# A change to a kernel

A Trainium2 kernel in raw Bass. Each change is traced through the code before it is run; then its result is given, and at the end why.

## The inputs

From the reference program:

~~~python
kernel_name = 'mk_prb_d1_jaxref_r8_05ca56'
~~~

The reference program's inputs, by name, type and shape:

~~~text
L0_attn_x: float32 [16, 256, 128]
L0_attn_conv_w: float32 [128, 1, 4]
L0_attn_conv_b: float32 [128]
L0_attn_W_r: float32 [128, 128]
L0_attn_b_r: float32 [128]
L0_attn_W_i: float32 [128, 128]
L0_attn_b_i: float32 [128]
L0_attn_log_a: float32 [128]
L0_attn_W_out: float32 [128, 128]
L0_attn_gamma: float32 [128]
L0_ffn_Wr: float32 [128, 8]
L0_ffn_W1: float32 [8, 128, 512]
L0_ffn_W2: float32 [8, 512, 128]
~~~

## The kernel

This version passes the check below. Parts that the changes do not touch are left out, as marked.

~~~python
from contextlib import ExitStack
import concourse.bass as bass
from concourse import mybir
F32 = mybir.dt.float32
I32 = mybir.dt.int32
F16 = mybir.dt.float16
F32R = mybir.dt.float32r
ALU = mybir.AluOpType
ACT = mybir.ActivationFunctionType
AX_X = mybir.AxisListType.X
P = 128
B, L, D = 16, 256, 128
T = B * L
E, F = 8, 512
CAP = T // E
C = 4
TC = T // C
SC = TC // L
NH = 8
HT = T // NH
NT = T // P
NP = 2
PT = NT // NP
KF = F // P
WW = F + KF * D
ST = CAP // P
NS = E * ST
TAPS = 4
RUN = 4
LN_EPS = 1e-5
RMS_EPS = 1e-6
LOGA_FLOOR = -20.0
ROUND = 1.5 * 2.0 ** 30
ROUTER = 0
WR_T, WI_T, WO_T = E, E + D, E + 2 * D
CONV_W = E + 3 * D
CONV_B, BIAS_R, BIAS_I, LOG_A = (CONV_W + TAPS + i for i in range(4))
NPAR = LOG_A + 1
def rglru_moe_kernel(nc, x, params, gamma, weights, xn_rows, y_rows, out):
    x_rows = x.rearrange("b l d -> (b l) d")
    out_rows = out.rearrange("b l d -> (b l) d")
    def tile_rows(dram, t0, nt):
        return dram[t0 * P:(t0 + nt) * P, :].rearrange("(g p i) d -> p g (i d)", p=P, i=RUN)
    def runs(buf, t0, nt):
        return buf[:, t0 * D:(t0 + nt) * D].rearrange("p (g w) -> p g w", w=RUN * D)
    def own_rows(dram, t0, nt):
        return dram[0:T, :].rearrange("(p t) d -> p t d", t=NT)[:, t0:t0 + nt, :]
    def tiles(buf, t0, nt):
        return buf[:, t0 * D:(t0 + nt) * D].rearrange("p (t d) -> p t d", d=D)
    with ExitStack() as ctx:
        def sb(name, shape, dt=F32):
            return ctx.enter_context(nc.sbuf_tensor(name, shape, dt))
        def psum(name):
            return ctx.enter_context(nc.psum_tensor(name, [P, 512], F32))
        def sem(name):
            return ctx.enter_context(nc.semaphore(name))
# ... lines 57 to 64 left out
        xc = sb("xc", [P, T])
        dec = sb("dec", [P, T])
        inp = sb("inp", [P, T])
        sca = sb("sca", [P, T])
        h_sb = sb("h_sb", [P, KF * CAP])
        xc_hi = sb("xc_hi", [P, TC], F32R)
        xc_lo = sb("xc_lo", [P, TC], F32R)
        wog = sb("wog", [P, D])
        wg_hi = sb("wg_hi", [P, 2 * D], F32R)
# ... lines 74 to 96 left out
        nmr = sb("nmr", [P, NT])
        half_b = sb("half_b", [P, 2])
        lna = sb("lna", [P, 8])
        top = sb("top", [P, NT])
# ... lines 101 to 122 left out
        rms = sb("rms", [P, NT])
        values = inp[:, T // 2:T].bitcast(F16).rearrange("p (v t) -> p v t", t=NT)
        zeros = sca[:, 0:TC]
        gathered = xn_tok
        hs = xnT
        ordered = xc
        ybuf = dec
        xT = dec
        bank = [psum(f"bank{i}") for i in range(8)]
        tp = [bank[0], bank[1]]
        conv_bank = [bank[1], bank[3]]
        xn_bank = [bank[4], bank[5], bank[0]]
        centred = bank[7][:, 0:P]
        gate = [bank[4], bank[5]]
        hbank = [bank[0], bank[1], bank[2]]
        xg_bank = bank[3]
# ... lines 139 to 141 left out
        before = [bank[7][:, 0:E * PT], bank[6][:, 2 * E * PT:3 * E * PT]]
        totals = bank[7][:, E * NT:E * NT + E]
        obank = [bank[4], bank[5], bank[7]]
        IN_OBANK = (1, 2, 2, 2, 2, 2, 1, 1)
        FOLDED = {NH - 2: xg_bank, NH - 1: tb}
        SPLIT_K = ((E - 2) * KF + 2) % 3
        def tile_of(e, s):
            if e == E - 1 and s >= 1:
                return hbank[s - 1][:, 0:D]
            if e == E - 2 and s < ST // 2:
                return hbank[SPLIT_K][:, s * D:(s + 1) * D]
            return tb[:, s * D:(s + 1) * D]
        UNITS = ((0, 4), (4, 4), (8, 8), (16, 8), (24, 8))
        NU = len(UNITS)
# ... lines 156 to 181 left out
        xT_act = sem("xT_act")
        xn_tp = sem("xn_tp")
        xnT_done = sem("xnT_done")
        logits_done = sem("logits_done")
        route = sem("route")
        onehot_done = sem("onehot_done")
        run_done = sem("run_done")
        before_done = sem("before_done")
        shift_done = sem("shift_done")
        scaled_done = sem("scaled_done")
        exp_done = sem("exp_done")
        lo_done = sem("lo_done")
        hi_done = sem("hi_done")
        low_done = sem("low_done")
        table_done = sem("table_done")
        dump_done = sem("dump_done")
        idx_done = sem("idx_done")
        any_done = sem("any_done")
        any_in = sem("any_in")
        prob_done = sem("prob_done")
        conv_mm = sem("conv_mm")
        conv_act = sem("conv_act")
        conv_dve = sem("conv_dve")
        wg_hi_done = sem("wg_hi_done")
        wg_lo_done = sem("wg_lo_done")
        xc_hi_done = sem("xc_hi_done")
        xc_lo_done = sem("xc_lo_done")
        gate_mm = sem("gate_mm")
        gate_free = sem("gate_free")
        decay_done = sem("decay_done")
        square_done = sem("square_done")
        clip_done = sem("clip_done")
        scale_done = sem("scale_done")
        gated_done = sem("gated_done")
        input_done = sem("input_done")
        scan_done = sem("scan_done")
        order_done = sem("order_done")
        o_mm = sem("o_mm")
        wog_done = sem("wog_done")
        fold_mm = sem("fold_mm")
        ssq_done = sem("ssq_done")
        rms_std = sem("rms_std")
        rms_done = sem("rms_done")
        attn_done = sem("attn_done")
        sum_done = sem("sum_done")
        gather_in = [sem(f"gather_in{e}") for e in range(E)]
        w_hi_done = sem("w_hi_done")
        w_lo_done = sem("w_lo_done")
        xg_tp = sem("xg_tp")
        xg_done = sem("xg_done")
        xg_lo_done = sem("xg_lo_done")
        h_mm = sem("h_mm")
        h_done = sem("h_done")
        y_mm = sem("y_mm")
        y_done = sem("y_done")
        scattered = sem("scattered")
        y_in = [sem(f"y_in{n}") for n in range(NH)]
        weighed = sem("weighed")
        final_done = sem("final_done")
        stored = sem("stored")
        block = ctx.enter_context(nc.Block())
        POOL_TILES = (2, 3, 6, 7, 10, 11, 14, 15, 18, 19, 22, 23, 26, 27, 30)
        ACT_TILES = (0, 1, 4, 5, 8, 9, 12, 13, 16, 17, 20, 21, 24, 25, 28, 29, 31)
        COUNT_AT = 6
        PE_CONV = 2
        def normalised(eng, n):
            for done, mine in ((norm_act, ACT_TILES), (norm_pool, POOL_TILES)):
                count = sum(t < 4 * (n + 1) for t in mine)
                if count:
                    eng.wait_ge(done, count)
        def transposed(eng, n):
            eng.wait_ge(xT_act, n + 1)
        def convolved(eng, n):
            if n < PE_CONV:
                eng.wait_ge(conv_act, n + 1)
            else:
                eng.wait_ge(conv_dve, TAPS * (n // 2))
        LOW_STARTS = (0, 8, 16, 22, 28)
        PE_AT = {0: "gates1", 1: "gates2", 2: "gates3", 4: "project0", 5: "project2", 6: "project4",
                 7: "project6 fold6 project7 fold7"}
        PE_AFTER = {4: "project1", 5: "project3", 6: "project5"}
        ACT_AT = {0: "decay0 gates1", 1: "gates2", 2: "square2 gates3", 3: "scale0", 4: "order0 order1 scale2",
                  5: "order2 scale3 squares1 order3", 6: "order4 order5 squares3", 7: "squares6 squares7"}
        ACT_AFTER = {0: "lead2 decay1", 1: "lead3 decay2", 2: "lead4 decay3", 3: "lead5 scale1 square3", 4: "lead6 squares0",
                     5: "lead7 squares2", 6: "order6 order7 squares4 squares5"}
        DVE_AT = {0: "gated0 clip0", 1: "gated1", 2: "clip2", 4: "recur2 clip3"}
        DVE_LATE = {0: "taps3 split2", 1: "split3 clip1 gated2", 2: "gated3", 3: "recur0 recur1 gamma0",
                    4: "recur3 recur4 recur5", 5: "rows0 rows1 recur6 recur7", 6: "rows2 rows3", 7: "rows4 rows5 rows6 rows7"}
        DVE_AFTER = {}
        def stages(plan, e, names):
            for word in plan.get(e, "").split():
                stage = word.rstrip("0123456789")
                names[stage](int(word[len(stage):]))
        @block.sync
        def _(sp):
            for u, (t0, nt) in enumerate(UNITS):
                sp.dma_start(runs(x_tok, t0, nt), tile_rows(x_rows, t0, nt)).then_inc(x_in[u], 16)
            sp.wait_ge(x_in[NU - 1], 16)
            def first_weights(e):
                sp.dma_start(w_raw[:, e, :], weights[:, e * WW:(e + 1) * WW]).then_inc(w_in[e], 16)
            first_weights(0)
            for u, (t0, nt) in enumerate(UNITS):
                normalised(sp, (t0 + nt) // 4 - 1)
                sp.dma_start(own_rows(xn_rows, t0, nt), tiles(xn_tok, t0, nt)).then_inc(xn_out, 16)
# ... lines 286 to 289 left out
            for c in range(C):
                sp.dma_start(y_rows[c * TC:(c + 1) * TC, :].rearrange("(p j) d -> p (j d)", p=P),
                             zeros).then_inc(zero_out, 16)
            for e in range(2, E):
# ... lines 294 to 303 left out
        def _(pool):
# ... lines 305 to 330 left out
            def normalise(u):
                t0, nt = UNITS[u]
                pool.wait_ge(nmr_done, u + 1)
                for t in range(t0, t0 + nt):
                    if t in POOL_TILES:
                        g.tensor_scalar(xn_tok[:, t * D:(t + 1) * D], x_tok[:, t * D:(t + 1) * D], rstd[:, t:t + 1],
                                        nmr[:, t:t + 1], ALU.mult, ALU.add).then_inc(norm_pool, 1)
            def number(part):
                v0, v1 = part * P // 4, (part + 1) * P // 4
                g.iota(values[:, v0:v1, :], [[1, P // 4], [0, NT]], base=v0, channel_multiplier=0,
                       **exact).then_inc(valued, 1)
# ... lines 342 to 348 left out
            for k in range(TAPS):
                g.tensor_scalar(diag[:, k, :], ident[:, :], par[:, CONV_W + k:CONV_W + k + 1], 0.0, ALU.mult,
                                ALU.add).then_inc(diag_done, 1)
            normalise(3)
            normalise(4)
            def gather(e):
                if e > 0:
                    pool.wait_ge(xn_tp, e + 1)
                for s in range(e * ST, (e + 1) * ST):
                    g.indirect_dma_start(gathered[:, s * D:(s + 1) * D], None, xn_rows,
                                         bass.IndirectOffsetOnAxis(ap=idx_in[:, s:s + 1], axis=0)
                                         ).then_inc(gather_in[e], 16)
            def scatter(e):
                for s in range(e * ST, (e + 1) * ST):
                    if e == E - 1:
                        pool.wait_ge(y_done, s + 1)
                    elif e == E - 2:
                        pool.wait_ge(y_done, (s // 2 + 1) * 2)
                    else:
                        pool.wait_ge(y_done, ST * (e + 1))
                    g.indirect_dma_start(y_rows, bass.IndirectOffsetOnAxis(ap=idx_out[:, s:s + 1], axis=0),
                                         gathered[:, s * D:(s + 1) * D], None,
                                         bounds_check=T - 1, oob_is_err=False).then_inc(scattered, 16)
# ... lines 372 to 377 left out
            AHEAD = 4
# ... lines 379 to 387 left out
        def _(pe):
# ... lines 389 to 392 left out
            def router(n):
                if n == 0:
                    pe.wait_ge(router_w, 1)
                transposed(pe, n)
                for t in range(4 * n, 4 * n + 4):
                    o = t % PT * E
                    last = mm((bank[6], bank[2])[t // PT][:, o:o + D], xT[:, t * P:(t + 1) * P], w_router[:, :],
                              start=True, stop=True)
                last.then_inc(logits_done, 1)
            def counts(h):
                if h == 0:
# ... lines 404 to 419 left out
            def table_of(h):
                pe.wait_ge(hi_done, h + 1)
                for t in range(h * PT, (h + 1) * PT):
                    if t in LOW_STARTS:
                        pe.wait_ge(low_done, LOW_STARTS.index(t) + 1)
                    last = mm(table, low_eq[:, :, t], hi_val[:, h, :, :, t - h * PT].rearrange("p e s -> p (e s)"),
                              start=(t == 0), stop=(t == NT - 1))
                if h == NP - 1:
                    last.then_inc(table_done, 1)
            def columns_of(n):
                normalised(pe, n)
                if n >= 3:
                    pe.wait_ge(xnT_done, n - 2)
                elif n == 2:
                    transposed(pe, NH - 2)
                for i in range(4):
                    t = 4 * n + i
                    last = nc.tensor.transpose(xn_bank[n % 3][:, i * P:(i + 1) * P],
                                               xn_tok[:, t * D:(t + 1) * D], ident[:, :])
                last.then_inc(xn_tp, 1)
            for n in range(NH):
                for u, (t0, nt) in enumerate(UNITS):
                    if t0 == 4 * n:
                        pe.wait_ge(x_in[u], 16)
                if n >= 2:
                    transposed(pe, n - 2)
                for i in range(4):
                    t = 4 * n + i
                    last = nc.tensor.transpose(tp[n % 2][:, i * P:(i + 1) * P],
                                               x_tok[:, t * D:(t + 1) * D], ident[:, :])
                last.then_inc(tp_done, 1)
                if n == 0:
                    pe.wait_ge(par_in, 16)
                    pe.wait_ge(centre_done, 1)
                    mm(centred, centre[:, :], par[:, ROUTER:ROUTER + D], start=True, stop=True).then_inc(centre_mm, 1)
                if n >= 1:
                    router(n - 1)
                if n == COUNT_AT:
                    counts(0)
            columns_of(0)
            router(NH - 1)
            def conv(n, first, last_tap):
                if n == 0 and first == 0:
                    pe.wait_ge(diag_done, TAPS)
                if first == 0:
                    pe.wait_ge(xnT_done, n + 1)
                    if n == 0:
                        transposed(pe, NH - 1)
                    if n == 1:
                        pe.wait_ge(idx_done, 2)
                cols = slice(n * HT, (n + 1) * HT)
                bnk = conv_bank[n % 2][:, :]
                src = xnT[:, cols].rearrange("d (s l) -> d s l", l=L)
                dst = bnk.rearrange("d (s l) -> d s l", l=L)
                for back in range(first, last_tap):
                    if back == 0:
                        ins = mm(bnk, diag[:, TAPS - 1, :], xnT[:, cols], start=True, stop=False)
                    else:
                        ins = mm(dst[:, :, back:], diag[:, TAPS - 1 - back, :], src[:, :, 0:L - back],
                                 start=False, stop=(back == TAPS - 1))
                if last_tap == TAPS:
                    ins.then_inc(conv_mm, 1)
            def gate_half(c, i):
                n = 4 * c + i
                convolved(pe, 2 * c + i % 2)
                if n >= 2:
                    pe.wait_ge(gate_free, n - 1)
                else:
                    pe.wait_ge(xnT_done, NH)
                if c == 0:
                    w = WR_T if i < 2 else WI_T
                    mm(gate[n % 2][:, :], par[:, w:w + D], xc[:, (i % 2) * HT:(i % 2 + 1) * HT],
                       start=True, stop=True).then_inc(gate_mm, 1)
                    return
                if c == 1:
                    pe.wait_ge(wg_lo_done, 1)
                pe.wait_ge(xc_lo_done, 2 * (c - 1) + i % 2 + 1)
                w = slice(0, D) if i < 2 else slice(D, 2 * D)
                half = slice((i % 2) * HT, (i % 2 + 1) * HT)
                mm(gate[n % 2][:, :], wg_hi[:, w], xc_hi[:, half], start=True, stop=False)
                mm(gate[n % 2][:, :], wg_hi[:, w], xc_lo[:, half], start=False, stop=False)
                mm(gate[n % 2][:, :], wg_lo[:, w], xc_hi[:, half], start=False, stop=True).then_inc(gate_mm, 1)
            def gates(c):
                for i in range(4):
                    gate_half(c, i)
            for n in range(1, 3):
                columns_of(n)
            conv(0, 0, 2)
            counts(1)
            for h in range(NP):
                last = mm(totals, ones[:, :], run[:, h, :, PT - 1], start=(h == 0), stop=(h == NP - 1))
            last.then_inc(before_done, 1)
            table_of(0)
            columns_of(3)
            conv(0, 2, 3)
            table_of(1)
            conv(0, 3, TAPS)
            for n in range(4, NH):
                columns_of(n)
            conv(1, 0, TAPS)
            def turn(e):
                pe.wait_ge(gather_in[e], 16 * ST)
                if e == 0:
                    pe.wait_ge(conv_act, PE_CONV)
                else:
                    pe.wait_ge(xg_lo_done, e)
                for i in range(ST):
                    s = e * ST + i
                    last = nc.tensor.transpose(xg_bank[:, i * P:(i + 1) * P],
                                               gathered[:, s * D:(s + 1) * D], ident[:, :])
                last.then_inc(xg_tp, 1)
            def up(e):
                pe.wait_ge(xg_lo_done, e + 1)
                pe.wait_ge(w_lo_done, e + 1)
                for k in range(KF):
                    n = e * KF + k
                    if n >= 3:
                        pe.wait_ge(h_done, n - 2)
                    if e == E - 1 and n % 3 == SPLIT_K:
                        pe.wait_ge(y_done, ST * (E - 2) + ST // 2)
                    b = hbank[n % 3][:, :]
                    w = slice(k * P, (k + 1) * P)
                    mm(b, w_hi[:, e % 2, w], xg_hi[:, :], start=True, stop=False)
                    mm(b, w_hi[:, e % 2, w], xg_lo[:, :], start=False, stop=False)
                    mm(b, w_lo[:, e % 2, w], xg_hi[:, :], start=False, stop=True).then_inc(h_mm, 1)
            def down(e):
                if e == 0:
                    pe.wait_ge(idx_done, 2)
                else:
                    pe.wait_ge(y_done, ST * e)
                if e == E - 2:
                    pe.wait_ge(h_done, KF * e + 3)
                for s in range(ST):
                    for k in range(KF):
                        if s == 0:
                            pe.wait_ge(h_done, KF * e + k + 1)
                        last = mm(tile_of(e, s), h_sb[:, k * CAP + s * P:k * CAP + (s + 1) * P],
                                  w_raw[:, e, F + k * D:F + (k + 1) * D], start=(k == 0), stop=(k == KF - 1))
                    if s == ST - 1 or e == E - 1 or (e == E - 2 and s == ST // 2 - 1):
                        last.then_inc(y_mm, 1)
            def project(n):
                pe.wait_ge(order_done, n + 1)
                if n in (2, 4):
                    pe.wait_ge(scan_done, {2: 6, 4: 8}[n])
                if n >= 3:
                    pe.wait_ge(sum_done, n - 2)
                else:
                    pe.wait_ge(gate_free, 4 * C)
                    pe.wait_ge(dump_done, 1)
                for i in range(4):
                    t = 4 * n + i
                    last = mm(obank[n % 3][:, i * D:(i + 1) * D], ordered[:, t * P:(t + 1) * P],
                              par[:, WO_T:WO_T + D], start=True, stop=True)
                last.then_inc(o_mm, 1)
            def fold(n):
                pe.wait_ge(wog_done, 1)
                if n == NH - 1:
                    pe.wait_ge(y_done, ST * (E - 1) + 1)
                for i in range(4):
                    t = 4 * n + i
                    last = mm(FOLDED[n][:, i * D:(i + 1) * D], ordered[:, t * P:(t + 1) * P], wog[:, :],
                              start=True, stop=True)
                last.then_inc(fold_mm, 1)
            names = {"gates": gates, "project": project, "fold": fold}
            gate_half(0, 0)
            turn(0)
            gate_half(0, 1)
            gate_half(0, 2)
            up(0)
            gate_half(0, 3)
            for e in range(E):
                if e + 1 < E:
                    turn(e + 1)
                down(e)
                stages(PE_AT, e, names)
                if e + 1 < E:
                    up(e + 1)
                stages(PE_AFTER, e, names)
        @block.scalar
        def _(act):
            a = nc.scalar.activation
            act.dma_start(par[:, :], params).then_inc(par_in, 16)
            nc.scalar.preload_act_table_set("sqrt_and_others")
            def root(u):
                t0, nt = UNITS[u]
                if u == 0:
                    act.wait_ge(eps_done, 3)
                act.wait_ge(stat_done, (t0 + nt) // 2)
                a(std[:, t0:t0 + nt], stats[:, t0:t0 + nt, 2], ACT.Sqrt, bias=eps[:, 0:1],
                  scale=1.0 / D).then_inc(std_done, 1)
            def normalise(n):
                act.wait_ge(nmr_done, 1 + next(u for u, (t0, nt) in enumerate(UNITS) if 4 * n < t0 + nt))
                for t in range(4 * n, 4 * n + 4):
                    if t in ACT_TILES:
                        a(xn_tok[:, t * D:(t + 1) * D], x_tok[:, t * D:(t + 1) * D], ACT.Identity,
                          scale=rstd[:, t:t + 1], bias=nmr[:, t:t + 1]).then_inc(norm_act, 1)
            def untile(n):
                act.wait_ge(tp_done, n + 1)
                a(xT[:, n * HT:(n + 1) * HT], tp[n % 2][:, :], ACT.Copy).then_inc(xT_act, 1)
            def keep_columns(n):
                act.wait_ge(xn_tp, n + 1)
                a(xnT[:, n * HT:(n + 1) * HT].rearrange("d (p i) -> d p i", i=RUN),
                  xn_bank[n % 3][:, :].rearrange("d (i p) -> d p i", i=RUN), ACT.Copy).then_inc(xnT_done, 1)
            root(0)
# ... lines 624 to 633 left out
            normalise(3)
            root(3)
            untile(5)
            untile(6)
            normalise(4)
            normalise(5)
            root(4)
            untile(7)
            keep_columns(0)
            normalise(6)
            normalise(7)
            for n in range(1, 4):
                keep_columns(n)
            def lead(e):
                act.wait_ge(w_in[e], 16)
                if e >= 2:
                    act.wait_ge(h_mm, KF * (e - 1))
                a(w_hi[:, e % 2, :], w_raw[:, e, 0:F], ACT.Copy).then_inc(w_hi_done, 1)
            nc.scalar.preload_act_table_set("natural_log_exp_and_others")
            act.wait_ge(coef, 1)
            a(lna[:, 1:2], lna[:, 0:1], ACT.Exp, scale=-1.0).then_inc(lna_act, 1)
            lead(0)
            for n in range(4, NH):
                keep_columns(n)
            lead(1)
            act.wait_ge(scaled_done, 1)
            a(shifted[:, :, :], shifted[:, :, :], ACT.Exp).then_inc(exp_done, 1)
            def biased(n):
                act.wait_ge(conv_mm, n + 1)
                a(xc[:, n * HT:(n + 1) * HT], conv_bank[n % 2][:, :], ACT.Identity,
                  bias=par[:, CONV_B:CONV_B + 1]).then_inc(conv_act, 1)
            def gate_half(c, i):
                n = 4 * c + i
                dst, bias = (dec, 0) if i < 2 else (inp, 1)
                act.wait_ge(gate_mm, n + 1)
                if c == 2 and i == 2:
                    act.wait_ge(low_done, len(LOW_STARTS))
                o = c * TC + (i % 2) * HT
                a(dst[:, o:o + HT], gate[n % 2][:, :], ACT.Tanh, bias=half_b[:, bias:bias + 1],
                  scale=0.5).then_inc(gate_free, 1)
            def gates(c):
                for i in range(4):
                    gate_half(c, i)
            def square(c):
                cols = slice(c * TC, (c + 1) * TC)
                act.wait_ge(decay_done, c + 1)
                a(sca[:, cols], dec[:, cols], ACT.Square).then_inc(square_done, 1)
            def decay(c):
                cols = slice(c * TC, (c + 1) * TC)
                if c == 0:
                    act.wait_ge(coef, 6)
                    act.wait_ge(zero_out, 16 * C)
                act.wait_ge(gate_free, 4 * c + 2)
                a(dec[:, cols], dec[:, cols], ACT.Exp, bias=lna[:, 5:6], scale=lna[:, 5:6]).then_inc(decay_done, 1)
                if c < 2:
                    square(c)
            def columns(e):
                act.wait_ge(xg_tp, e + 1)
                a(xg_hi[:, :], xg_bank[:, :], ACT.Copy).then_inc(xg_done, 1)
            def relu(e):
                if e == 0:
                    act.wait_ge(any_in, 16)
                for k in range(KF):
                    n = e * KF + k
                    act.wait_ge(h_mm, n + 1)
                    a(h_sb[:, k * CAP:(k + 1) * CAP], hbank[n % 3][:, :], ACT.Relu).then_inc(h_done, 1)
            def scale(c):
                cols = slice(c * TC, (c + 1) * TC)
                act.wait_ge(clip_done, c + 1)
                a(sca[:, cols], sca[:, cols], ACT.Sqrt, bias=quarter).then_inc(scale_done, 1)
            def order(n):
                cols = slice(n * HT, (n + 1) * HT)
                act.wait_ge(scan_done, n + 1)
                a(ordered[:, cols].rearrange("d (i p) -> d p i", i=RUN),
                  hs[:, cols].rearrange("d (p i) -> d p i", i=RUN), ACT.Copy).then_inc(order_done, 1)
            def squares(n):
                act.wait_ge(o_mm, n + 1)
                for i in range(4):
                    t = 4 * n + i
                    if t >= 1:
                        act.wait_ge(ssq_done, t)
                    a(sq[:, :], obank[n % 3][:, i * D:(i + 1) * D], ACT.Square,
                      accum_out=ssq[:, t:t + 1]).then_inc(ssq_done, 1)
                act.wait_ge(ssq_done, 4 * (n + 1))
                a(rms[:, 4 * n:4 * n + 4], ssq[:, 4 * n:4 * n + 4], ACT.Sqrt, bias=eps[:, 1:2],
                  scale=1.0 / D).then_inc(rms_std, 1)
            act.wait_ge(coef, 5)
            a(lna[:, 4:5], lna[:, 3:4], ACT.Ln).then_inc(lna_act, 1)
# ... lines 722 to 730 left out
            gate_half(0, 3)
            names = {"gates": gates, "decay": decay, "lead": lead, "scale": scale, "squares": squares,
                     "order": order, "square": square}
            for e in range(E):
# ... lines 735 to 740 left out
            def weigh(n):
                act.wait_ge(y_in[n], 16)
                for t in range(4 * n, 4 * n + 4):
                    a(ybuf[:, t * D:(t + 1) * D], ybuf[:, t * D:(t + 1) * D], ACT.Copy,
                      scale=prob[:, t:t + 1]).then_inc(weighed, 1)
            def store(n):
                act.wait_ge(final_done, n + 1)
                act.dma_start(tile_rows(out_rows, 4 * n, 4), runs(ybuf, 4 * n, 4)).then_inc(stored, 16)
# ... lines 749 to 758 left out
        def _(dve):
# ... lines 760 to 767 left out
            dve.wait_ge(ident_done, 1)
            v.tensor_scalar(centre[:, :], ident[:, :], -1.0 / D, None, ALU.add).then_inc(centre_done, 1)
            log_a = par[:, LOG_A:LOG_A + 1]
            def moments(u):
                t0, nt = UNITS[u]
                dve.wait_ge(x_in[u], 16)
                for t in range(t0, t0 + nt, 2):
                    v.bn_stats(stats[:, t:t + 2, :].rearrange("p t c -> p (t c)"),
                               x_tok[:, t * D:(t + 2) * D].rearrange("p (j d) -> p d j", j=2)
                               ).then_inc(stat_done, 1)
            def inverse(u):
                t0, nt = UNITS[u]
                cols = slice(t0, t0 + nt)
                dve.wait_ge(std_done, u + 1)
                v.reciprocal(rstd[:, cols], std[:, cols]).then_inc(rstd_done, 1)
                dve.wait_ge(rstd_done, u + 1)
                v.scalar_tensor_tensor(nmr[:, cols], stats[:, cols, 1], -1.0, rstd[:, cols], ALU.mult,
                                       ALU.mult).then_inc(nmr_done, 1)
            moments(0)
            dve.wait_ge(centre_mm, 1)
# ... lines 788 to 792 left out
            v.tensor_scalar(lna[:, 0:1], log_a, LOGA_FLOOR, None, ALU.max).then_inc(coef, 1)
            v.tensor_scalar(lna[:, 6:7], log_a, -LOGA_FLOOR, 0.0, ALU.add, ALU.min).then_inc(coef, 1)
            v.tensor_scalar(half_b[:, :], par[:, BIAS_R:BIAS_I + 1], 0.5, None, ALU.mult).then_inc(coef, 1)
            inverse(2)
            moments(3)
            results = [0]
            def put(ins):
                results[0] += 1
                ins.then_inc(route, 1)
                return results[0]
            def need(n):
                dve.wait_ge(route, n)
            def per_token(ap, n):
                return ap.unsqueeze(2).to_broadcast([P, n, E])
            lg = [part.rearrange("p (t e) -> p t e", e=E) for part in logits]
            number = [0] * NP
            def marks(h):
# ... lines 810 to 815 left out
                need(put(v.tensor_tensor_scan(nth[:, t, :].rearrange("p t e -> p (t e)"),
                                              emask[:, t, :].rearrange("p t e -> p (t e)"),
                                              eq[:, t, :].rearrange("p t e -> p (t e)"), 0.0, ALU.mult, ALU.add)))
                v.tensor_scalar(onehot[:, h, :, :], nth[:, t, :].rearrange("p t e -> p e t"), 1.0, None,
                                ALU.is_equal).then_inc(onehot_done, 1)
                dve.wait_ge(onehot_done, h + 1)
                v.tensor_tensor_scan(run[:, h, :, :].rearrange("p e t -> p (e t)"),
                                     tmask[:, :, :].rearrange("p e t -> p (e t)"),
                                     onehot[:, h, :, :].rearrange("p e t -> p (e t)"), 0.0, ALU.mult,
                                     ALU.add).then_inc(run_done, 1)
                if h == 0:
                    dve.wait_ge(consts, 7)
                number[h] = put(v.tensor_tensor(numbered[:, h, :, :], onehot[:, h, :, :],
                                                tok_id[:, t].unsqueeze(1).to_broadcast([P, E, PT]), ALU.mult))
            def over(ap, n):
                return ap.unsqueeze(1).to_broadcast([P, n, PT])
            def ranks(h):
                t = slice(h * PT, (h + 1) * PT)
                dve.wait_ge(before_done, h + 1)
                need(put(v.tensor_tensor(picked[:, h, :, :].rearrange("p e t -> p (e t)"), before[h],
                                         onehot[:, h, :, :].rearrange("p e t -> p (e t)"), ALU.mult)))
                need(put(v.tensor_reduce(rank[:, t], picked[:, h, :, :].rearrange("p e t -> p t e"), AX_X, ALU.add)))
                need(put(v.tensor_scalar(hi16[:, t], rank[:, t], ROUND, -ROUND, ALU.add, ALU.add)))
                v.scalar_tensor_tensor(lo16[:, t], rank[:, t], P / 2 - 0.5, hi16[:, t], ALU.add,
                                       ALU.subtract).then_inc(lo_done, 1)
            def places(h):
# ... lines 842 to 845 left out
                v.tensor_tensor(hi_val[:, h, :, :, :],
                                numbered[:, h, :, :].unsqueeze(2).to_broadcast([P, E, ST, PT]),
                                in_block[:, h, :, :].unsqueeze(1).to_broadcast([P, E, ST, PT]), ALU.mult
                                ).then_inc(hi_done, 1)
                if h == 0:
                    dve.wait_ge(valued, 4)
                dve.wait_ge(lo_done, h + 1)
                for t0, t1 in zip(LOW_STARTS, LOW_STARTS[1:] + (NT,)):
                    if h * PT <= t0 < (h + 1) * PT:
                        v.tensor_tensor(low_eq[:, :, t0:t1], values[:, :, t0:t1],
                                        lo16[:, t0:t1].unsqueeze(1).to_broadcast([P, P, t1 - t0]),
                                        ALU.is_equal).then_inc(low_done, 1)
            marks(0)
            inverse(3)
# ... lines 860 to 867 left out
            need(put(v.tensor_tensor(empty[:, :, :], slot_in[:, :].unsqueeze(1).to_broadcast([P, E, ST]),
                                     totals.unsqueeze(2).to_broadcast([P, E, ST]), ALU.is_ge)))
            need(put(v.tensor_tensor(dump[:, :, :], empty[:, :, :], spare[:, :, :], ALU.mult)))
            v.tensor_scalar(dump[:, :, :], dump[:, :, :], float(T // 2), None, ALU.add).then_inc(dump_done, 1)
            dve.wait_ge(dump_done, 1)
            dve.wait_ge(table_done, 1)
            v.tensor_scalar(idx_in[:, :], table, float(T // 2), None, ALU.add).then_inc(idx_done, 1)
            v.tensor_tensor(idx_out[:, :], table, dump[:, :, :].rearrange("p e s -> p (e s)"),
                            ALU.add).then_inc(idx_done, 1)
            for h in range(NP):
                t = slice(h * PT, (h + 1) * PT)
# ... lines 879 to 881 left out
            v.tensor_tensor(shifted[:, :, :], shifted[:, :, :], per_token(rstd[:, :], NT),
                            ALU.mult).then_inc(scaled_done, 1)
            dve.wait_ge(lna_act, 1)
            v.tensor_scalar(lna[:, 2:3], lna[:, 1:2], 1.0, None, ALU.add).then_inc(coef, 1)
            dve.wait_ge(coef, 4)
            v.reciprocal(lna[:, 3:4], lna[:, 2:3]).then_inc(coef, 1)
            def weights_rest(e):
                dve.wait_ge(w_hi_done, e + 1)
                v.tensor_tensor(w_lo[:, e % 2, :], w_raw[:, e, 0:F], w_hi[:, e % 2, :].bitcast(F32),
                                ALU.subtract).then_inc(w_lo_done, 1)
            weights_rest(0)
            taps = [0]
            def convolve(first, last):
                cols = slice(first * HT, last * HT)
                src = xnT[:, cols].rearrange("d (s l) -> d s l", l=L)
                dst = xc[:, cols].rearrange("d (s l) -> d s l", l=L)
                for back in range(TAPS):
                    k = CONV_W + TAPS - 1 - back
                    if back == 0:
                        ins = v.tensor_scalar(xc[:, cols], xnT[:, cols], par[:, k:k + 1],
                                              par[:, CONV_B:CONV_B + 1], ALU.mult, ALU.add)
                    else:
                        dve.wait_ge(conv_dve, taps[0])
                        ins = v.scalar_tensor_tensor(dst[:, :, back:], src[:, :, 0:L - back], par[:, k:k + 1],
                                                     dst[:, :, back:], ALU.mult, ALU.add)
                    ins.then_inc(conv_dve, 1)
                    taps[0] += 1
            def columns_rest(e):
                dve.wait_ge(xg_done, e + 1)
                v.tensor_tensor(xg_lo[:, :], xg_bank[:, :], xg_hi[:, :].bitcast(F32),
                                ALU.subtract).then_inc(xg_lo_done, 1)
            def clip(c):
                cols = slice(c * TC, (c + 1) * TC)
                dve.wait_ge(square_done, c + 1)
                v.tensor_scalar(sca[:, cols], sca[:, cols], 1.0, -0.25, ALU.min, ALU.mult).then_inc(clip_done, 1)
            def halves(c):
                return [slice(n * HT, (n + 1) * HT) for n in (2 * c, 2 * c + 1)]
            def gated(c):
                dve.wait_ge(gate_free, 4 * c + 4)
                convolved(dve, 2 * c)
                convolved(dve, 2 * c + 1)
                for half in halves(c):
                    last = v.scalar_tensor_tensor(inp[:, half], inp[:, half], 1.0, xc[:, half], ALU.add, ALU.mult)
                last.then_inc(gated_done, 1)
            def recur(n):
                cols = slice(n * HT, (n + 1) * HT)
                given = obank[IN_OBANK[n]][:, :]
                dve.wait_ge(scale_done, n // 2 + 1)
                dve.wait_ge(gated_done, n // 2 + 1)
                if n >= 1:
                    dve.wait_ge(scan_done, n)
                if n == 6:
                    dve.wait_ge(sum_done, 2)
                v.tensor_tensor(given, inp[:, cols], sca[:, cols], ALU.mult).then_inc(input_done, 1)
                dve.wait_ge(input_done, n + 1)
                for s in range(HT // L):
                    o = n * HT + s * L
                    last = v.tensor_tensor_scan(hs[:, o:o + L], dec[:, o:o + L], given[:, s * L:(s + 1) * L], 0.0,
                                                ALU.mult, ALU.add)
                last.then_inc(scan_done, 1)
            def evict(e):
                if e < E - 2:
                    dve.wait_ge(y_mm, e + 1)
                    v.tensor_copy(gathered[:, e * ST * D:(e + 1) * ST * D], tb[:, :]).then_inc(y_done, ST)
                    return
                if e == E - 2:
                    for i in range(2):
                        t = e * ST + i * ST // 2
                        half = (hbank[SPLIT_K][:, 0:2 * D], tb[:, 2 * D:4 * D])[i]
                        dve.wait_ge(y_mm, e + 1 + i)
                        v.tensor_copy(gathered[:, t * D:(t + 2) * D], half).then_inc(y_done, ST // 2)
                    return
                for s in range(ST):
                    dve.wait_ge(y_mm, e + 2 + s)
                    t = e * ST + s
                    v.tensor_copy(gathered[:, t * D:(t + 1) * D], tile_of(e, s)).then_inc(y_done, 1)
            def rows(n):
                dve.wait_ge(rms_std, n + 1)
                if n == 0:
                    dve.wait_ge(gam_in, 16)
                v.reciprocal(rms[:, 4 * n:4 * n + 4], rms[:, 4 * n:4 * n + 4]).then_inc(rms_done, 1)
                dve.wait_ge(rms_done, n + 1)
                if n in FOLDED:
                    dve.wait_ge(fold_mm, n - min(FOLDED) + 1)
                    for i in range(4):
                        t = 4 * n + i
                        own = x_tok[:, t * D:(t + 1) * D]
                        last = v.scalar_tensor_tensor(own, FOLDED[n][:, i * D:(i + 1) * D], rms[:, t:t + 1], own,
                                                      ALU.mult, ALU.add)
                    last.then_inc(sum_done, 1)
                    return
                for i in range(4):
                    t = 4 * n + i
                    o = obank[n % 3][:, i * D:(i + 1) * D]
                    v.scalar_tensor_tensor(o, o, rms[:, t:t + 1], gam[:, :], ALU.mult, ALU.mult).then_inc(attn_done, 1)
                dve.wait_ge(attn_done, 4 * (n + 1))
                cols = slice(4 * n * D, 4 * (n + 1) * D)
                v.tensor_tensor(x_tok[:, cols], x_tok[:, cols], obank[n % 3][:, :], ALU.add).then_inc(sum_done, 1)
            def scaled_projection(_):
                dve.wait_ge(gam_in, 16)
                v.tensor_tensor(wog[:, :], par[:, WO_T:WO_T + D], gam[:, :], ALU.mult).then_inc(wog_done, 1)
            def taps_of_chunk(c):
                convolve(2 * c, 2 * c + 2)
            def split_gates():
                v.tensor_copy(wg_hi[:, :], par[:, WR_T:WR_T + 2 * D]).then_inc(wg_hi_done, 1)
                dve.wait_ge(wg_hi_done, 1)
                v.tensor_tensor(wg_lo[:, :], par[:, WR_T:WR_T + 2 * D], wg_hi[:, :].bitcast(F32),
                                ALU.subtract).then_inc(wg_lo_done, 1)
            def split(c):
                convolved(dve, 2 * c + 1)
                if c >= 2:
                    dve.wait_ge(gate_mm, 4 * c)
                halves_of = [slice(i * HT, (i + 1) * HT) for i in range(2)]
                for i, half in enumerate(halves_of):
                    v.tensor_copy(xc_hi[:, half], xc[:, c * TC + i * HT:c * TC + (i + 1) * HT]).then_inc(xc_hi_done, 1)
                for i, half in enumerate(halves_of):
                    dve.wait_ge(xc_hi_done, 2 * (c - 1) + i + 1)
                    v.tensor_tensor(xc_lo[:, half], xc[:, c * TC + i * HT:c * TC + (i + 1) * HT],
                                    xc_hi[:, half].bitcast(F32), ALU.subtract).then_inc(xc_lo_done, 1)
            def probability():
                kept = put(v.tensor_scalar(keep[:, :], hi16[:, :], float(CAP), None, ALU.is_lt))
                dve.wait_ge(exp_done, 1)
                need(put(v.tensor_reduce(top[:, :], shifted[:, :, :], AX_X, ALU.add)))
                need(put(v.reciprocal(prob[:, :], top[:, :])))
                need(kept)
                v.tensor_tensor(prob[:, :], prob[:, :], keep[:, :], ALU.mult).then_inc(prob_done, 1)
                dve.wait_ge(lna_act, 2)
                v.tensor_scalar(lna[:, 5:6], lna[:, 4:5], lna[:, 6:7], 4.0, ALU.add, ALU.mult).then_inc(coef, 1)
            names = {"gated": gated, "clip": clip, "recur": recur, "rows": rows, "taps": taps_of_chunk, "split": split,
                     "gamma": scaled_projection}
# ... lines 1012 to 1030 left out
            for n in range(NH):
                dve.wait_ge(y_in[n], 16)
                dve.wait_ge(sum_done, n + 1)
                if n % 2 == 0:
                    for t in range(4 * n, 4 * n + 4):
                        cols = slice(t * D, (t + 1) * D)
                        last = v.scalar_tensor_tensor(ybuf[:, cols], ybuf[:, cols], prob[:, t:t + 1], x_tok[:, cols],
                                                      ALU.mult, ALU.add)
                else:
                    cols = slice(n * HT, (n + 1) * HT)
                    dve.wait_ge(weighed, 4 * (n // 2 + 1))
                    last = v.tensor_tensor(ybuf[:, cols], ybuf[:, cols], x_tok[:, cols], ALU.add)
                last.then_inc(final_done, 1)
def kernel(**inputs):
    import numpy as _np
# ... lines 1046 to 1061 left out
    args = [nc.dram_tensor(n, v.shape, mybir.dt.from_np(v.dtype), kind="ExternalInput").ap()
            for n, v in arrays.items()]
    xn_rows = nc.dram_tensor("xn_rows", (T, D), F32, kind="Internal").ap()
    y_rows = nc.dram_tensor("y_rows", (2 * T, D), F32, kind="Internal").ap()
    out = nc.dram_tensor("out_0", (B, L, D), F32, kind="ExternalOutput").ap()
# ... lines 1067 to 1070 left out
~~~

## The check

Each version is built for the chip and then run in the instruction-level simulator with its race detector on. The run must end, and the outputs must be finite and agree with the reference within bounds. A version can fail by a data race, a semaphore race, a deadlock, NaN or inf, wrong values, a read of memory that it has not written, or a refusal by the build. The simulator fills memory that was never written with NaN and refuses most reads of bytes that still belong to an earlier tile. The race detector takes semaphore waits and drains, with what follows from them, as order. Queue order serves between TensorE's matmuls and transposes, except in the row-tile case below; on another engine it does not order a compute instruction's write after an earlier compute instruction's read, whatever the distance. It also counts as data races, when nothing orders them, two engines on one PSUM bank and 32-partition quadrant, reads included; two matmuls from different row tiles of one tiling mode into one bank and quadrant; and two Pool instructions in which different Q7 cores both read or both write the same 16 partitions, the cores being counted from each operand's start partition. A wait on an engine's compute instruction covers its earlier compute instructions. Most reads of SBUF or PSUM bytes last written under another tensor's name are refused, padding included.

## Change 1, to the kernel above

~~~diff
--- before.py
+++ after.py
@@ -212,6 +212,7 @@
         square_done = sem("square_done")
         clip_done = sem("clip_done")
         scale_done = sem("scale_done")
+        tanh_done = sem("tanh_done")
         gated_done = sem("gated_done")
         input_done = sem("input_done")
         scan_done = sem("scan_done")
@@ -482,8 +483,10 @@
             def gate_half(c, i):
                 n = 4 * c + i
                 convolved(pe, 2 * c + i % 2)
-                if n >= 2:
-                    pe.wait_ge(gate_free, n - 1)
+                if i >= 2:
+                    pe.wait_ge(gate_free, 2 * c + i - 1)
+                elif c >= 1:
+                    pe.wait_ge(gated_done, 2 * (c - 1) + i + 1)
                 else:
                     pe.wait_ge(xnT_done, NH)
                 if c == 0:
@@ -564,7 +567,8 @@
                 if n >= 3:
                     pe.wait_ge(sum_done, n - 2)
                 else:
-                    pe.wait_ge(gate_free, 4 * C)
+                    pe.wait_ge(gate_free, 2 * C)
+                    pe.wait_ge(gated_done, 2 * C)
                     pe.wait_ge(dump_done, 1)
                 for i in range(4):
                     t = 4 * n + i
@@ -664,13 +668,13 @@
                   bias=par[:, CONV_B:CONV_B + 1]).then_inc(conv_act, 1)
             def gate_half(c, i):
                 n = 4 * c + i
-                dst, bias = (dec, 0) if i < 2 else (inp, 1)
                 act.wait_ge(gate_mm, n + 1)
-                if c == 2 and i == 2:
-                    act.wait_ge(low_done, len(LOW_STARTS))
-                o = c * TC + (i % 2) * HT
-                a(dst[:, o:o + HT], gate[n % 2][:, :], ACT.Tanh, bias=half_b[:, bias:bias + 1],
-                  scale=0.5).then_inc(gate_free, 1)
+                if i < 2:
+                    o = c * TC + i * HT
+                    a(dec[:, o:o + HT], gate[n % 2][:, :], ACT.Tanh, bias=half_b[:, 0:1], scale=0.5).then_inc(gate_free, 1)
+                else:
+                    a(gate[n % 2][:, :], gate[n % 2][:, :], ACT.Tanh, bias=half_b[:, 1:2],
+                      scale=0.5).then_inc(tanh_done, 1)
             def gates(c):
                 for i in range(4):
                     gate_half(c, i)
@@ -683,7 +687,7 @@
                 if c == 0:
                     act.wait_ge(coef, 6)
                     act.wait_ge(zero_out, 16 * C)
-                act.wait_ge(gate_free, 4 * c + 2)
+                act.wait_ge(gate_free, 2 * c + 2)
                 a(dec[:, cols], dec[:, cols], ACT.Exp, bias=lna[:, 5:6], scale=lna[:, 5:6]).then_inc(decay_done, 1)
                 if c < 2:
                     square(c)
@@ -917,17 +921,16 @@
             def halves(c):
                 return [slice(n * HT, (n + 1) * HT) for n in (2 * c, 2 * c + 1)]
             def gated(c):
-                dve.wait_ge(gate_free, 4 * c + 4)
-                convolved(dve, 2 * c)
-                convolved(dve, 2 * c + 1)
-                for half in halves(c):
-                    last = v.scalar_tensor_tensor(inp[:, half], inp[:, half], 1.0, xc[:, half], ALU.add, ALU.mult)
-                last.then_inc(gated_done, 1)
+                for i, half in enumerate(halves(c)):
+                    convolved(dve, 2 * c + i)
+                    dve.wait_ge(tanh_done, 2 * c + i + 1)
+                    v.scalar_tensor_tensor(inp[:, half], gate[i][:, :], 1.0, xc[:, half], ALU.add,
+                                           ALU.mult).then_inc(gated_done, 1)
             def recur(n):
                 cols = slice(n * HT, (n + 1) * HT)
                 given = obank[IN_OBANK[n]][:, :]
                 dve.wait_ge(scale_done, n // 2 + 1)
-                dve.wait_ge(gated_done, n // 2 + 1)
+                dve.wait_ge(gated_done, 2 * C)
                 if n >= 1:
                     dve.wait_ge(scan_done, n)
                 if n == 6:
~~~

### Trace

1. Hunks in order.
- Semaphores: `tanh_done` is added.
- PE `gate_half`: the wait before banks 4/5 is rewritten with `gate_free` and `gated_done`.
- PE `project`: `gate_free` 16 becomes `gate_free` 8 plus `gated_done` 8.
- ACT `gate_half`: the i<2 halves still write `dec` and count on `gate_free`. The i>=2 halves now write Tanh in place in gate[n%2] and count on `tanh_done`. The `low_done` wait is removed.
- ACT `decay`: the threshold becomes 2c+2.
- DVE `gated`: reads PSUM gate[i] and `xc`, writes `inp`, and increments per half.
- DVE `recur`: waits `gated_done` 8.

2. Counts. `gate_free` is incremented only for i<2, twice per chunk, and reaches 8. `tanh_done` also reaches 8, and `gated_done` gets 2 × 4 = 8. `project` waits 8 and 8, so the totals are reachable. `decay(c)` waits 2c+2: c=0 gives 2, c=1 gives 4, c=3 gives 8. Each is exactly the two `dec` halves of its chunk. Each semaphore has one incrementing engine, so no wait can be met by a foreign increment.

3. Bank pairing. ACT at n=4c+2 uses gate[0] and at n=4c+3 uses gate[1]. DVE reads `gate[i]` after `tanh_done` 2c+i+1. For c=0 that is i=0 with value 1 and bank 4, then i=1 with value 2 and bank 5. For c=2 the values are 5 and 6, for c=3 they are 7 and 8. The half and the bank agree, because half i has offset c*TC+i*HT = (2c+i)*HT.

4. Does PE overwrite a bank too early, or meet another engine on it?
- c=0, i=0,1: waits `xnT_done` 8, so ACT has finished with xn_bank there.
- c=0, i=2: `gate_free` 1, ACT has read bank 4. i=3: `gate_free` 2, bank 5 has been read.
- c=1, i=0: `gated_done` 1, DVE has read bank 4, which itself followed `tanh_done` 1, so ACT's in-place write is covered. i=1: `gated_done` 2.
- c=1, i=2: `gate_free` 3. i=3: `gate_free` 4.
- c=3, i=0,1: `gated_done` 5 and 6. i=2,3: `gate_free` 7 and 8.

On each bank the chain is PE, ACT, PE, ACT, DVE, PE, every link with a semaphore on the engine instruction. That satisfies the Trainium skill's PSUM rule that accesses be kept apart by bank and quadrant.

5. Are the operands legal? ACT reads and writes PSUM in fp32, 4-byte elements, on the same addresses elementwise. DVE takes one PSUM tensor (`gate[i]`) and one SBUF tensor (`xc`), and the skill's PSUM page permits one PSUM tensor input. The output is fp32 SBUF. A matmul later written there starts with `start=True`, so engine-written bytes are overwritten. All shapes are [128, 512].

6. `inp` and its alias. `values` is `inp[:, T // 2:T]` viewed as F16, and DVE reads it for `low_eq`. The writer of chunk 2 is now DVE itself, and queue order does not cover a write after an earlier read. Is that pair ordered? `table_of(1)` on PE waits `low_done` up to index 5 at t=28 and then increments `table_done`. DVE waits `dve.wait_ge(table_done, 1)` before `idx_in`, long before `gated(2)`. That closes it on DVE. The tanh chain gives it again: `tanh_done` 5 follows gate_mm 11, which follows `table_of(1)` on PE.

Removing the ACT wait loses no order either, since ACT's `gate_mm` waits inherit PE's `low_done` 5. The Pool iota writes are covered by `valued` 4. Names aliased in the left-out lines cannot be inspected, but the new DVE write waits on an ACT instruction that itself waited on the same gate_mm as the old write.

7. `inp` to `recur`. `gated` writes on DVE and `recur` reads on DVE after `gated_done` 8, so the read after write is ordered. `recur(0)` writes obank[1], which is bank 5, last read by DVE in `gated(3)` i=1. Off TensorE a same-engine write after read needs a wait or an explicit drain, and `gated_done` 8 is precisely such a wait. ACT and PE uses of bank 5 precede through `tanh_done` 8. `recur(1)` uses bank 7, untouched by the change.

8. Can the stronger `recur` wait block? DVE program order has `gated3` in DVE_LATE[2] and `recur0` in DVE_LATE[3], so 8 is due before it. `recur2` comes in DVE_AT[4], later still.

9. Does the new PE dependence on DVE make a cycle?
- gates1 (PE_AT[0]) needs `gated0` (DVE_AT[0]). That needs `tanh_done` 2 from `gate_half(0, 3)`, issued on PE before the loop, and `conv_act` 2. ACT's "decay0 gates1" puts decay0 first, which needs `gate_free` 2, `coef` 6 and zeros, none of them from gates1.
- gates2 (PE_AT[1]) needs `gated_done` 3 and 4 from `gated1` (DVE_AT[1]). This needs ACT gates1 in ACT_AT[0]. Before it DVE runs `split2`, which waits gate_mm 8, finished by gates1. PE's `down(1)` precedes gates2, so an `evict(1)` placed either side is served.
- gates3 (PE_AT[2]) needs 5 and 6 from `gated2` in DVE_LATE[1]. Ahead of it stand `split3` (gate_mm 12, from gates2) and `clip1` (`square_done` 2, from decay1 with `gate_free` 4, ACT_AFTER[0]). Both come from PE work before gates3, and ACT gates2 is in ACT_AT[1].
- project0 (PE_AT[4]) needs `gated3` in DVE_LATE[2], itself fed by ACT gates3 in ACT_AT[2].

The loop bodies on ACT and DVE (735 to 740, 1012 to 1030) are left out. A wait on `turn(e+1)` or `down(e)` is satisfiable before the PE_AT stage of the same e, so their usual placement causes no cycle.

10. Within PE, gates1 i=2 waits `gate_free` 3, produced by ACT `gate_half(1, 0)` after gate_mm 5. That is already issued, so the interleaving proceeds. The c=3 trip is the same with 7 and 15's predecessors.

11. `project` on banks 4 and 5. The last reader of bank 4 is `gated(3)` i=0 and of bank 5 i=1, both under `gated_done` 8. `order` writes `xc` as `ordered` only after `scan_done`, a DVE instruction later than every `gated` read, and later than `split` reads. `scan_done` covers these.

12. Values. Before: (tanh + 1) * xc through `inp`. Now the same fp32 expression reads tanh from PSUM, with bias column 1 and scale 0.5 as before. Every `inp` half is written: 8 halves for 4 chunks.

13. Weighing. No fault was found. The riskiest new access is DVE reading banks 4/5 between ACT's in-place Tanh and the next PE matmul. `dve.wait_ge(tanh_done, 2 * c + i + 1)` and `pe.wait_ge(gated_done, 2 * (c - 1) + i + 1)` close it on both sides. What risk remains is a cycle through the unseen loop bodies. The forecast is a pass.

Verdict before the run: it passes the check (chance of passing: 91 in 100).

### Result

The version passed the check. It also gave the right result on a Trainium2 chip.

## Why change 1 passed

A near version failed with a data race:

~~~text
RaceCondition: Single-core race (core 0)
WRITE(bank5) without proper synchronization with prior op READ(bank5) which is DVE instruction #129, but this WRITE is only synchronized with DVE instructions through #127.
Prior Instruction I-1757 : DVE TensorScalarPtr wait:S[tanh_done]>=8 out=[dt.float32@inp_set+3584:[[4096, 128], [1, 512]]] in=[dt.float32@bank5_set:[[512, 128], [1, 512]], 1, dt.float32@xc_set+3584:[[4096, 128], [1, 512]]] op0=AluOpType.add reverse0=False op1=AluOpType.mult reverse1=False apply_transpose=False is_tensor_scalar_addr=False is_scalar_tensor_tensor=True is_tensor_tensor_scan=False negate_second_output=False  update:S[gated_done]++1
[cut]
~~~

From that version to this one:

~~~diff
--- before.py
+++ after.py
@@ -931,5 +931,5 @@
                 given = obank[IN_OBANK[n]][:, :]
                 dve.wait_ge(scale_done, n // 2 + 1)
-                dve.wait_ge(gated_done, n + 1)
+                dve.wait_ge(gated_done, 2 * C)
                 if n >= 1:
                     dve.wait_ge(scan_done, n)
~~~

The tightest place is bank 5. Change 1 makes DVE its reader: `gated` takes `gate[i][:, :]`, and for half 7 that is bank 5. `recur(0)` then writes `given = obank[IN_OBANK[0]]`, obank[1], which is bank 5 too. Both run on DVE. The check's rule decides the case: off TensorE, queue order does not order a write after an earlier read.

`dve.wait_ge(gated_done, 2 * C)` keeps it right. The eighth increment comes from the read of half 7, so the wait covers that read and the earlier ones.

The near version waited `n + 1`, which is 1 for `recur(0)`. Its message names the prior reader I-1757, with `wait:S[tanh_done]>=8`, in `bank5_set` and out `inp_set+3584` (half 7). The write was synchronised only through DVE #127, while the reader is #129. The writer is cut from the message; it is likely the multiply in `recur(0)`.

In the kernel before the change ACT alone read the gate matmuls' results from the gate banks. `gated` waited for `gate_free` 4 * c + 4, 16 for the last chunk, before `recur(0)`, so `dve.wait_ge(gated_done, n // 2 + 1)` had only `inp` to guard.

On the other side, `pe.wait_ge(gated_done, 2 * (c - 1) + i + 1)` holds the next matmul until DVE has read the bank.

The trace in hindsight. The forecast was right. Step 7 decided it: it put `recur(0)` on bank 5, named the DVE read of `gated(3)` i=1, and closed the pair with `gated_done` 8, the very pair of the near version's message.

Step 11 is false where it says "The last reader of bank 4 is `gated(3)` i=0 and of bank 5 i=1, both under `gated_done` 8". Before `project(1)` writes bank 5, the scans of `recur(0)` read `given` there; `order_done` 2, which follows `scan_done` 2, covers them.

Steps 8 and 9 rested on the left-out loop bodies of ACT and DVE for where each stage falls. The pass settles that doubt: no cycle arises.

To carry over. When a change makes DVE read a PSUM bank that a later DVE instruction overwrites under another name, check that a wait, with what follows from it, or an explicit drain orders the writer after the last read of that bank, not just after the data it consumes itself.
